# A change to a kernel

A Trainium2 kernel in raw Bass. Each change is traced through the code before it is run; then its result is given, and at the end why.

## The inputs

From the reference program:

~~~python
kernel_name = 'mk_metaformer_d2_conv_nchw256_r2_0f2673'
~~~

The reference program's inputs, by name, type and shape:

~~~text
x: float32 [2, 128, 48, 48]
L0_conv_qkv_w: float32 [384]
L0_conv_qkv_b: float32 [384]
L0_conv_out_w: float32 [128, 128]
L0_conv_pos_table: float32 [225, 8]
L0_ffn_router_w: float32 [8, 128]
L0_ffn_w1: float32 [8, 128, 128]
L0_ffn_b1: float32 [8, 128]
L0_ffn_w2: float32 [8, 128, 128]
L0_ffn_b2: float32 [8, 128]
L1_conv_W1: float32 [1, 1, 9, 1, 1]
L1_conv_W2: float32 [32, 1, 9, 9]
L1_conv_conv1_w: float32 [32, 128]
L1_conv_conv1_b: float32 [32]
L1_conv_conv2_w: float32 [128, 32]
L1_conv_conv2_b: float32 [128]
L1_conv_gn1_g: float32 [32]
L1_conv_gn1_b: float32 [32]
L1_conv_gnm_g: float32 [32]
L1_conv_gnm_b: float32 [32]
L1_conv_gn2_g: float32 [128]
L1_conv_gn2_b: float32 [128]
L1_ffn_gate_w: float32 [128, 16]
L1_ffn_gate_b: float32 [16]
L1_ffn_w1: float32 [16, 128, 256]
L1_ffn_w2: float32 [16, 128, 256]
L1_ffn_w3: float32 [16, 256, 128]
~~~

## The kernel

This version passes the check below. Parts that the changes do not touch are left out, as marked.

~~~python
import concourse.bass as bass
from concourse import mybir
from contextlib import ExitStack
def metaformer_program(nc, x_tok, params, consts, pos_bias, out_wT, conv1_wT, conv2_wT, w2_rows, w1_conv,
                       router_wT, gate_wT, gate_b, moe0_w1, moe0_w2, moe0_b1, moe0_b2, moe1_w12, moe1_w3, out):
    fp32 = mybir.dt.float32
    i32 = mybir.dt.int32
    ALU = mybir.AluOpType
    ACT = mybir.ActivationFunctionType
    AX = mybir.AxisListType.X
    ds = bass.ds
    P = 128
    NB = 2
    IMG = 48
    NT = IMG * IMG
    TT = NT // P
    HEADS, HD, WS, WK = 8, 16, 4, 8
    NW = IMG // WS
    HW_ = NW // 2
    STEPS = 2 * NW
    Q = WS * WS
    KEYS = WK * WK
    GRID = NW + 1
    GROW = GRID * Q
    TG = 3
    NG = TT // TG
    EX = (8, 16)
    RING = 4
    GW = 1
    BITS = 4
    J = -(-((2 * NT + (P - 1) * EX[1]) // P) // RING) * RING
# ... lines 32 to 34 left out
    DN = NB * NG * EX[0]
    DLAG, DRING = 4, 5
    ROWS = EX[0] * TG
# ... lines 38 to 43 left out
    with ctx:
        def sb(name, shape, dt=fp32):
            return ctx.enter_context(nc.sbuf_tensor(name, shape, dt))
        def S(name):
            if name not in names:
                names[name] = ctx.enter_context(nc.semaphore(name))
            return names[name]
        banks = [ctx.enter_context(nc.psum_tensor(f"bank{i}", [P, 512], fp32)) for i in range(8)]
        xs_dram = [nc.dram_tensor(f"sorted_x{b}", (J * P, P), fp32).ap() for b in range(NB)]
        ys_dram = [nc.dram_tensor(f"sorted_y{b}", (J * P, P), fp32).ap() for b in range(NB)]
        xv_dram = [nc.dram_tensor(f"windows{b}", (GRID * GROW, P), fp32).ap() for b in range(NB)]
        comb_dram = [nc.dram_tensor(f"combine{b}", (NG * ROWS, P), fp32).ap() for b in range(NB)]
        XT = [sb(f"residual{b}", [P, TT, P]) for b in range(NB)]
        TN = [sb(f"normed{b}", [P, TT, P]) for b in range(NB)]
        QY = [sb(f"qy{b}", [P, NT]) for b in range(NB)]
        big = sb("padded_or_w12", [P, EX[1] * 512 + 4 * RING * P])
        KG = [big[:, b * GRID * GROW:(b + 1) * GRID * GROW].rearrange("p (y n) -> p y n", n=GROW) for b in range(NB)]
# ... lines 61 to 65 left out
        W12 = big[:, 0:EX[1] * 512].rearrange("p (e h) -> p e h", h=512)
# ... lines 67 to 72 left out
        CM = [sb(f"chan_major{b}", [P, NT]) for b in range(NB)]
# ... lines 74 to 86 left out
        CON = sb("consts", [P, 5 * P + HEADS // 2 + 2 + 32 + 7 * 32 + EMAX + J + TT + RING])
        IDN, TRI, ONE, G2, G8 = (CON[:, k * P:(k + 1) * P] for k in range(5))
# ... lines 89 to 95 left out
        (QW, QB, KW, KB, VW, VB, C1B, N1G, N1B, NMG, NMB, C2B, N2G, N2B) = (PRM[:, k:k + 1] for k in range(14))
# ... lines 97 to 106 left out
        RW = [sb("router_w", [P, EX[0]]), sb("gate_w", [P, EX[1]])]
        GB = sb("gate_b", [P, EX[1]])
        MXS = sb("score_max", [P, 2, HW_])
# ... lines 110 to 116 stand in the diff
        RV4 = sb("route_packed", [P, J // RING])
        EJ = sb("expert_cmp", [P, EMAX * J // 2])
        EPK = [sb(f"experts_of_tiles{b}", [P, WORDS], i32) for b in range(NB)]
        COMB = sb("combine", [P, NG, EX[0], TG])
        POS = [sb(f"slot{b}", [P, 2, TT], i32) for b in range(NB)]
        GATE = [sb(f"gate{b}", [P, 2, TT]) for b in range(NB)]
# ... lines 123 to 133 left out
        CMS = carve(1, 2 * P)[0]
        o = EX[1] * 512
        HB = [big[:, o + k * DG:o + (k + 1) * DG] for k in range(DRING)]
        XG, YG = ([big[:, o + (2 * k + h) * RING * P:o + (2 * k + h + 1) * RING * P].rearrange("p (r c) -> p r c", c=P)
                   for h in range(2)] for k in range(2))
        XS, YS = ([g[h][:, r, :] for h in range(2) for r in range(RING)] for g in (XG, YG))
# ... lines 140 to 144 left out
        def attend(step, n):
            def at(k):
                b, s = divmod(n - k, STEPS)
                return (n - k, b, s // 2) if 0 <= b < NB else None
            step(n % 2, at)
# ... lines 150 to 205 stand in the diff
            eng.wait_ge(S("t_full"), n + 1)
        def t_wait_read(eng, n):
            eng.wait_ge(S(f"t_read{t_banks[n]}"), t_turn[n] + 1)
# ... lines 209 to 214 stand in the diff
                t_wait_read(eng, max(n for n in last if t_banks[n] == k))
        def t_read(ins, n):
# ... lines 217 to 223 stand in the diff
            for k, a in enumerate(srcs):
                ins = nc.tensor.transpose(t_bank(n)[:, k * P:(k + 1) * P], a, IDN)
            ins.then_inc(S("t_full"), 1)
# ... lines 227 to 233 stand in the diff
        def through_buffer(h):
            return (J // RING + 1 - h) // 2
        def ys_free(eng, b, j, r, h):
            if r == 0 and (not isinstance(j, int) or b or j // RING >= 2):
                eng.wait_ge(S(f"ys_out{h}"), (j - RING * h) * (16 // (2 * RING)) + 16 * b * through_buffer(h))
        def gather_part(t):
            return t // TG if t < TT - 1 else NG
        def run(**phases):
            for name, *where in order:
                if name in phases:
                    phases[name](*where)
        def tile_groups(eng, b, step, lag, experts=True):
            E = EX[1]
# ... lines 247 to 275 left out
        def _(sp):
# ... lines 277 to 283 left out
            for dst, src in ((C1W, conv1_wT), (C2W, conv2_wT), (W1C, w1_conv), (RW[0], router_wT), (RW[1], gate_wT), (GB, gate_b)):
                sp.dma_start(dst[:, :], src).then_inc(S("small_in"), 16)
            sp.dma_start(W2R[:, :, :], w2_rows).then_inc(S("small_in"), 16)
# ... lines 287 to 289 left out
            sp.dma_start(B2D[:, :], moe0_b2).then_inc(S("moe0_in"), 16)
            sp.dma_start(W3[:, :, :, :], moe1_w3).then_inc(S("moe1_in"), 16)
# ... lines 292 to 320 stand in the diff
                    src = grid(b)[row + yb][hf:hf + NW].rearrange("(n w x) q c -> w (x q) n c", w=2, x=2)
                    for wl in range(2):
                        p0 = KEYS * wl + 2 * Q * yb
                        sp.dma_start(VT[n % 4][p0:p0 + 2 * Q], src[wl]).then_inc(S(f"v_in{n % 4}"), 16)
            def zero_fill(b):
                v = xs_dram[b].rearrange("(n r p) c -> n p r c", p=P, r=RING)
# ... lines 327 to 333 stand in the diff
                sp.dma_start(CMT[b][0:ROWS, :, :], comb_dram[b].rearrange("(g r) p -> r g p", r=ROWS)).then_inc(S(f"comb_rows{b}"), 16)
            def gates(k):
                b, q = divmod(k, 2 * NG)
                if k >= 3:
                    sp.wait_ge(S("gated"), 4 * (k - 2))
                rows = comb_dram[b][q * 4 * TG:(q + 1) * 4 * TG, :].rearrange("r p -> (r p)")
                sp.dma_start(GB_[k % 3].rearrange("p e n -> p (e n)"), rows.unsqueeze(0).broadcast_to([P, 4 * DG])).then_inc(S(f"gates{k % 3}"), 16)
            def moe(b):
# ... lines 342 to 364 left out
                for q in range(2 * turns, n):
                    if q + 2 < n:
                        load(q + 2, q % 2)
                    elif q == n - 1 and b == 0:
# ... lines 369 to 391 stand in the diff
            moe(0)
            moe(1)
            for b in range(NB):
                for g in range(NG):
                    sp.wait_ge(S("out_ready"), b * NG + g + 1)
                    sp.dma_start(out[b, :, g * TG:(g + 1) * TG, :], XT[b][:, g * TG:(g + 1) * TG, :]).then_inc(S("out_stored"), 16)
            sp.wait_ge(S("out_stored"), 16 * NB * NG)
        @block.gpsimd
        def _(pool):
# ... lines 401 to 440 left out
                nc.gpsimd.tensor_tensor(pn, pe_, RRC[:, hf, :].unsqueeze(2).broadcast_to([P, HW_, KEYS]), ALU.mult).then_inc(S("probs"), 1)
            def att(hf, at):
# ... lines 443 to 449 left out
                if at(-2):
                    queries(*at(-2))
# ... lines 452 to 458 stand in the diff
                    k = n // 4
                    pool.wait_ge(S("gelu"), n + 1)
                    if n % 4 == 0:
                        pool.wait_ge(S(f"gates{k % 3}"), 16 * (k // 3 + 1))
                    nc.gpsimd.tensor_tensor(HB[n % DRING], HB[n % DRING], GB_[k % 3][:, n % 4, :], ALU.mult).then_inc(S("gated"), 1)
            def pad(b):
                if b == 1:
                    pool.wait_ge(S("y_used"), DN)
# ... lines 467 to 488 left out
        def _(pe):
# ... lines 490 to 532 left out
            def att(hf, at):
# ... lines 534 to 539 left out
                if at(-1):
                    scores(*at(-1))
# ... lines 542 to 580 stand in the diff
                        pe.wait_ge(S("gelu"), n - 1)
                    nc.tensor.matmul(banks[HBANK[n % 2]][:, 0:DG], W1E[:, e, :], CM[b][:, g * DG:(g + 1) * DG],
                                     start=True, stop=True).then_inc(S("h_full"), 1)
                def ym(n):
                    gg, e = divmod(n, EX[0])
                    b, g = divmod(gg, NG)
                    acc = banks[YBANK[gg % 2]]
                    pe.wait_ge(S("gated"), n + 1)
# ... lines 589 to 594 stand in the diff
                    for t in range(TG):
                        ins = nc.tensor.matmul(acc[:, t * P:(t + 1) * P], HB[n % DRING][:, t * P:(t + 1) * P], W2E[:, e, :],
                                               start=False, stop=(e == EX[0] - 1 and t == TG - 1))
# ... lines 598 to 602 left out
            def route_b(b):
                E = EX[1]
                pe.wait_ge(S("chosen"), b + 1)
                nc.tensor.matmul(banks[6][:, 0:TT * E], TRI, RT[:, 5, 0:TT * E], start=True, stop=True)
# ... lines 607 to 613 stand in the diff
                def tx(j, r, h):
                    if r == 0:
# ... lines 616 to 618 left out
                    nc.tensor.transpose(banks[r % 2][:, 0:P], XS[h * RING + r], IDN).then_inc(S("x_transposed"), 1)
# ... lines 620 to 648 left out
            def group_stats(name, b):
# ... lines 650 to 653 left out
                nc.tensor.matmul(gn_cols((name, b)), mat, GVB[b][:, 0:2], start=True, stop=True).then_inc(S("gn_sum"), 1)
# ... lines 655 to 661 stand in the diff
                for hh in range(2):
# ... lines 663 to 665 left out
                ins.then_inc(S("conv1"), 1)
            def taps(b, first, last):
                if first == 0:
                    pe.wait_ge(S("hp_ready"), b + 1)
                    if b == 0:
                        pe.wait_ge(S("toeplitz"), 4)
                    else:
                        pe.wait_ge(S("y_read"), NB * NG)
                for m in range(first, last):
                    hh, n = divmod(m, KA * KX)
                    a, kx = divmod(n, KX)
                    ins = nc.tensor.matmul(banks[TAP[b][hh]][:, 0:HALF], TOEP[:, n, :],
                                           HP[b][:, hh * NW // 2 + a:hh * NW // 2 + a + NW // 2, kx:kx + IMG],
                                           start=(n == 0), stop=(n == KA * KX - 1))
                if last == 2 * KA * KX:
                    ins.then_inc(S("conv2"), 1)
            def conv2(b, n):
# ... lines 683 to 690 left out
                nc.tensor.matmul(banks[UP[b][n % k]][:, 0:HALF], C2W[32 * r:32 * r + 32, :], HC[b][32 * r:32 * r + 32, hh, :],
                                 start=True, stop=True).then_inc(S("up"), 1)
# ... lines 693 to 705 stand in the diff
                t_read(nc.scalar.activation(dst[:, g * TG * P:(g + 1) * TG * P], t_bank(n)[:, 0:TG * P], ACT.Copy), n)
            def lna(b, g):
                if b == 0 and g == 0:
                    act.wait_ge(S("q_scaled"), 1)
                n = group_no[("LNA", b, g)]
# ... lines 711 to 717 stand in the diff
                if n >= 2:
                    act.wait_ge(S("probs"), n - 1)
                nc.scalar.activation(PE_[hf], SB_[hf], ACT.Exp).then_inc(S("exps"), 1)
            def outs(n):
                hf = n % 2
                act.wait_ge(S("p_transposed"), n + 1)
# ... lines 724 to 731 left out
            def o_out(n, b, row):
# ... lines 733 to 738 left out
            def y_out(b, row):
                act.wait_ge(S("projected"), row + 1 + b * NW)
                nc.scalar.activation(QY[b][:, :].rearrange("p (r w h q) -> p r w h q", w=HW_, h=2, q=Q)[:, row].rearrange("p w h q -> p h w q"),
                                     banks[1][:, 0:NW * Q].rearrange("p (h w q) -> p h w q", h=2, q=Q), ACT.Copy).then_inc(S("attn_y"), 1)
            def att(hf, at):
# ... lines 744 to 748 left out
                    outs(at(3)[0])
# ... lines 750 to 756 stand in the diff
                    act.wait_ge(S("h_full"), n + 1)
# ... lines 758 to 760 left out
                    nc.scalar.activation(HB[n % DRING], banks[HBANK[n % 2]][:, 0:DG], ACT.Gelu, bias=B1C[:, e:e + 1]).then_inc(S("gelu"), 1)
            def moe(b):
# ... lines 763 to 792 left out
            def conv1(b):
# ... lines 794 to 810 left out
            def conv2(b, n):
# ... lines 812 to 814 left out
                nc.scalar.activation(cm[:, hh * NW * NW // 2:(hh + 1) * NW * NW // 2, r, :],
                                     banks[UP[b][n % len(UP[b])]][:, 0:HALF].rearrange("p (n x) -> p n x", x=WS),
                                     ACT.Identity, bias=C2B).then_inc(S("up_out"), 1)
            def conv_out(b, g):
                norm = gn_coef("XU", b)
                cols = slice(g * DG, (g + 1) * DG)
                nc.scalar.activation(QY[b][:, cols], CM[b][:, cols], ACT.Relu, **norm).then_inc(S("z3_ready"), 1)
            def route_a(l, b, g):
                if l == 1:
# ... lines 824 to 830 stand in the diff
            chain = [0]
            def link(ins):
                chain[0] += 1
                ins.then_inc(S("dve_chain"), 1)
                dve.wait_ge(S("dve_chain"), chain[0])
            tt, ts = nc.vector.tensor_tensor, nc.vector.tensor_scalar
            def tile_stats(b, g):
                for t in range(g * TG, (g + 1) * TG):
                    ins = nc.vector.bn_stats(STT[b][:, t, :], XT[b][:, t, :])
                if g == NG - 1:
# ... lines 841 to 865 stand in the diff
                ts(QS[:, 1:2], QB, HD ** -0.5, None, ALU.mult).then_inc(S("q_scaled"), 1)
                for a in range(2):
                    ins = ts(OWP[:, a, :], OWT[:, :], PAR[:, a:a + 1], None, ALU.mult)
                link(ins)
# ... lines 870 to 875 stand in the diff
                link(nc.vector.tensor_copy(right[:, NW, 0:NW], right[:, NW - 1, 0:NW, :, WS - 1:WS].broadcast_to([P, NW, WS, WS])))
                rows = KG[k].rearrange("p y (x a e) -> p y a x e", a=WS, e=WS)
                nc.vector.tensor_copy(rows[:, NW], rows[:, NW - 1, WS - 1:WS].broadcast_to([P, WS, GRID, WS])).then_inc(S("edge"), 1)
# ... lines 879 to 888 left out
            def sums(n):
# ... lines 890 to 895 left out
                nc.vector.reciprocal(RRC[:, hf, :], RSM[:, hf, :]).then_inc(S("rsum"), 1)
            def att(hf, at):
# ... lines 898 to 901 left out
            def add_group(m, b, g):
# ... lines 903 to 932 stand in the diff
                    link(nc.vector.tensor_reduce(v[2], row(0), AX, ALU.max))
# ... lines 934 to 967 stand in the diff
                if g:
# ... lines 969 to 973 left out
            def slots(b):
                l, E = 1, EX[1]
                c = TT * E
                row, v, over_e, over_t = route_views(l)
# ... lines 978 to 1014 left out
            def moe(b):
# ... lines 1016 to 1020 left out
                def first(j, r):
# ... lines 1022 to 1024 left out
                    tt(HID[r][:, :], SG[r % 2][:, :], banks[2 + r % 2][:, 256:512], ALU.mult).then_inc(S("hid1"), 1)
                def step(j, r, h, expert, load):
# ... lines 1027 to 1029 left out
                    if ok(0):
                        weights(j, r, expert(0))
# ... lines 1032 to 1038 stand in the diff
                for g in range(NG):
                    for part in range(g, g + (2 if g == NG - 1 else 1)):
                        tiles = [t for t in range(g * TG, (g + 1) * TG) if gather_part(t) == part]
                        dve.wait_ge(S(f"gathered{part}"), 16 * 2 * len(tiles) * (b + 1))
                        for k in range(2):
                            for t in tiles:
                                ins = nc.vector.scalar_tensor_tensor(XT[b][:, t, :], G[k][:, t, :], GATE[b][:, k, t:t + 1], XT[b][:, t, :], ALU.mult, ALU.add)
# ... lines 1046 to 1068 left out
            def conv1(b):
# ... lines 1070 to 1075 left out
            def conv2(b):
                dve.wait_ge(S("z_ready"), b + 1)
                dve.wait_ge(S("up_out"), 8 * (b + 1))
                gn(("XU", b), [CM[b][:, k * NT // 6:(k + 1) * NT // 6] for k in range(6)], N2G, N2B)
            def conv_sum(b, g):
# ... lines 1081 to 1089 stand in the diff
    P, E, J, TT = 128, 16, 52, 18
    p = np.arange(P)
# ... lines 1092 to 1100 left out
def kernel(**inputs):
# ... lines 1102 to 1106 left out
    P = 128
# ... lines 1108 to 1114 left out
    index = ((qi - 4 * ky - ty + 7) * 15 + (qj - 4 * kx - tx + 7)).reshape(16, 64)
# ... lines 1116 to 1138 left out
    for name in arrays:
        arrays[name] = np.ascontiguousarray(arrays[name])
        args.append(nc.dram_tensor("in_" + name, arrays[name].shape, _mybir.dt.from_np(arrays[name].dtype), kind="ExternalInput").ap())
    args.append(nc.dram_tensor("out", (2, P, 18, P), _mybir.dt.float32, kind="ExternalOutput").ap())
# ... lines 1143 to 1146 left out
~~~

## The check

Each version is built for the chip and then run in the instruction-level simulator with its race detector on. The run must end, and the outputs must be finite and agree with the reference within bounds. A version can fail by a data race, a semaphore race, a deadlock, NaN or inf, wrong values, a read of memory that it has not written, or a refusal by the build. The simulator fills memory that was never written with NaN and refuses most reads of bytes that still belong to an earlier tile.

## Change 1, to the kernel above

~~~diff
--- before.py
+++ after.py
@@ -110,7 +110,7 @@
         RSM = sb("prob_sum", [P, 2, HW_])
         RRC = sb("prob_rsum", [P, 2, HW_])
         STT = [sb(f"ln_stats{b}", [P, TT, 6]) for b in range(NB)]
-        LNV = sb("ln_values", [P, 6, TT])
+        LNV = [sb(f"ln_values{k}", [P, 7, TT]) for k in range(2)]
         RT = sb("route", [P, 6, EMAX * TT])
         RS = sb("route_small", [P, 8, EMAX])
         RV = sb("route_rows", [P, 4, TT])
@@ -150,56 +150,79 @@
         block = ctx.enter_context(nc.Block())
         def groups(kind, *where):
             return [(kind, *where, g) for g in range(NG)]
-        def spread(first, last, pieces):
-            marks = {}
-            for n, *some in pieces:
-                marks.setdefault(n, []).extend(some)
-            assert all(first <= n < last for n in marks)
-            for n in range(first, last):
-                yield ("D", n)
-                yield from marks.get(n, ())
         def every(start, step, pieces):
             return [(start + int(k * step), piece) for k, piece in enumerate(pieces)]
         def taps(b, first, last):
             return [("XT", b, m, min(m + 3, last)) for m in range(first, last, 3)]
+        def normed(*ln):
+            return [("LN", *ln), ("SQ", *ln), ("LV", *ln), *groups("LT", *ln)]
+        def choice(l, b, first, last):
+            return [("RC", l, b, k) for k in range(first, last)]
         def routing(l, b):
-            return [("LN", "LR", l, b), ("SQ", "LR", l, b), *groups("LT", "LR", l, b), *groups("RT", l, b)]
-        def normed(*ln):
-            return [("LN", *ln), ("SQ", *ln), *groups("LT", *ln)]
-        half = DN // 2
-        early = dict(every(1, 1, [*groups("ST", 1), ("LN", "LNA", 1), ("SQ", "LNA", 1)]) + every(10, 1, groups("LT", "LNA", 1)) + [(17, ("EDGE", 1))])
-        early_t = dict(every(11, 1, groups("LNA", 1)))
-        order = [("PRE",), *groups("ST", 0), *normed("LNA", 0), *groups("LNA", 0), ("EDGE", 0)]
-        for n in range(NB * STEPS + 8):
-            order += [("A", n), *[d[n] for d in (early, early_t) if n in d]]
-        order += [*groups("YA", 0), *routing(0, 0), *groups("AN", "LR", 0, 0)]
-        order += spread(0, 4, [])
-        order += [("RC", 0, 0), ("RE", 0, 0), ("RX", 0), *groups("YA", 1), ("LN", "LR", 0, 1), ("SQ", "LR", 0, 1), *groups("LT", "LR", 0, 1)]
-        order += spread(4, half + DLAG, [
-            *every(10, 1, groups("RT", 0, 1)), *every(12, 4, groups("AN", "LR", 0, 1)),
-            (17, ("RC", 0, 1)), (19, ("RE", 0, 1)), (33, ("RX", 1))])
-        order += normed("XL", 0)
-        order += spread(half + DLAG, DN + DLAG, [
-            *every(58, 1, groups("XG", 0)), *every(60, 3, groups("AN", "XL", 0)),
-            (65, ("XC", 0)), (66, ("XCE", 0), ("GN", "XC", 0)), (69, ("GS", "XC", 0)), (71, ("GQ", "XC", 0)), (73, ("XCH", 0)),
-            *every(75, 1, taps(0, 0, 54)), (93, ("GN", "XM", 0)), (95, ("GS", "XM", 0)), (97, ("GQ", "XM", 0)), (98, ("XMH", 0))])
-        order += [*normed("XL", 1), *[("XU", 0, n) for n in range(8)], ("GN", "XU", 0), ("GS", "XU", 0), ("GQ", "XU", 0),
-                  *groups("XUH", 0), *groups("XG", 1), ("XC", 1), ("XCE", 1), ("GN", "XC", 1), ("GS", "XC", 1), ("GQ", "XC", 1), ("XCH", 1),
-                  *taps(1, 0, 9), *groups("XZ", 0), *groups("AN", "XL", 1), *taps(1, 9, 24),
-                  *routing(1, 0), *taps(1, 24, 36), ("RC", 1, 0), ("RE", 1, 0), *taps(1, 36, 54), ("RS", 0),
-                  ("GN", "XM", 1), ("GS", "XM", 1), ("GQ", "XM", 1), ("XMH", 1), *[("XU", 1, n) for n in range(8)],
-                  ("GN", "XU", 1), ("GS", "XU", 1), ("GQ", "XU", 1), *groups("XUH", 1), *groups("XZ", 1),
-                  *routing(1, 1), ("RC", 1, 1), ("RE", 1, 1), ("RS", 1),
+            return [*normed("LR", l, b), *groups("RT", l, b), ("LG", l, b), ("RC", l, b, 0), ("RE", l, b)]
+        def beside(kind, first, last, pieces):
+            marks = {}
+            for n, piece in pieces:
+                marks.setdefault(n, []).append(piece)
+            assert all(first <= n < last for n in marks)
+            for n in range(first, last):
+                yield (kind, n)
+                yield from marks.get(n, ())
+        half, shared = DN // 2, NB * STEPS
+        order = [("PRE",), *groups("ST", 0), *normed("LNA", 0)]
+        for g in range(NG):
+            order += [("LNA", 0, g), ("KE", 0, g)]
+        order += [("EDGE", 0)]
+        order += beside("A", 0, shared + 8, [
+            *every(0, 0.5, groups("ST", 1)), (2, ("LN", "LNA", 1)), (2, ("SQ", "LNA", 1)), (3, ("LV", "LNA", 1)), *every(3, 1, groups("LT", "LNA", 1)),
+            *every(5, 2, groups("LNA", 1)), *every(6, 2, groups("KE", 1)), (17, ("EDGE", 1)),
+            *every(12, 4, groups("YA", 0)), *every(13, 4, groups("YS", 0)),
+            (34, ("LN", "LR", 0, 0)), (34, ("SQ", "LR", 0, 0)), (35, ("LV", "LR", 0, 0)), *every(36, 1, groups("LT", "LR", 0, 0)),
+            *every(37, 1.5, groups("RT", 0, 0)), (46, ("LG", 0, 0)), (47, ("RC", 0, 0, 0)), (47, ("RE", 0, 0)), *every(48, 1, choice(0, 0, 1, 6)),
+            (53, ("RX", 0)), *every(36, 4, groups("YA", 1)[:5]), *every(37, 4, groups("YS", 1)[:5])])
+        order += [("YA", 1, NG - 1), ("YS", 1, NG - 1), ("LN", "LR", 0, 1)]
+        order += beside("D", 0, half + DLAG, [
+            (3, ("SQ", "LR", 0, 1)), (3, ("LV", "LR", 0, 1)), *every(5, 2, groups("LT", "LR", 0, 1)), *every(7, 2, groups("RT", 0, 1)),
+            *every(2, 4, groups("AN", "LR", 0, 0)), (19, ("LG", 0, 1)), (20, ("RC", 0, 1, 0)), (21, ("RE", 0, 1)), *every(22, 1, choice(0, 1, 1, 6)),
+            (33, ("RX", 1)), *every(28, 4, groups("AN", "LR", 0, 1))])
+        order += [("LN", "XL", 0)]
+        order += beside("D", half + DLAG, DN + DLAG, [
+            (52, ("SQ", "XL", 0)), (52, ("LV", "XL", 0)), *every(53, 1, groups("LT", "XL", 0)), *every(54, 1, groups("XG", 0)),
+            *every(56, 2, groups("AN", "XL", 0)), (61, ("XC", 0)), (62, ("XCE", 0)), (62, ("GN", "XC", 0)), (65, ("GS", "XC", 0)), (67, ("GQ", "XC", 0)),
+            (69, ("XCH", 0)), *every(71, 1, taps(0, 0, 54)), (89, ("GN", "XM", 0)), (91, ("GS", "XM", 0)), (93, ("GQ", "XM", 0)), (95, ("XMH", 0)),
+            *every(96, 1, [("XU", 0, n) for n in range(4)])])
+        order += [*normed("XL", 1), *[("XU", 0, n) for n in range(4, 8)], ("GN", "XU", 0), *groups("XG", 1), ("GS", "XU", 0), ("GQ", "XU", 0),
+                  ("XC", 1), ("XCE", 1), ("GN", "XC", 1), ("GS", "XC", 1), ("GQ", "XC", 1), ("XCH", 1), *groups("XUH", 0),
+                  *taps(1, 0, 9), *groups("XZ", 0), *groups("AN", "XL", 1), *taps(1, 9, 24), *routing(1, 0), *taps(1, 24, 54),
+                  *choice(1, 0, 1, 6), ("GN", "XM", 1), ("GS", "XM", 1), ("RP", 0), ("GQ", "XM", 1), ("XMH", 1), ("RS", 0),
+                  *[("XU", 1, n) for n in range(8)], ("GN", "XU", 1), ("GS", "XU", 1), ("GQ", "XU", 1), *groups("XUH", 1), *groups("XZ", 1),
+                  *routing(1, 1), *choice(1, 1, 1, 6), ("RP", 1), ("RS", 1),
                   *[("M", b) for b in range(NB)], *[("F", b) for b in range(NB)]]
-        group_no = {ph: k for k, ph in enumerate(ph for ph in order if ph[0] in ("LNA", "YA", "RT", "XG", "XZ"))}
+        group_no = {ph: k for k, ph in enumerate(ph for ph in order if ph[0] in ("LNA", "YA", "RT", "LG", "RX", "XG", "XZ"))}
         lns = [ph[1:] for ph in order if ph[0] == "LN"]
         gns = [ph[1:] for ph in order if ph[0] == "GN"]
         normed_by = {"LNA": ("LNA",), "XG": ("XL",), "RT": ("LR",)}
-        in_attention = [ph[0] == "LNA" and ph[1] == 1 for ph in group_no]
+        first_a, last_a = order.index(("A", 0)), order.index(("A", shared + 7))
+        in_attention = [first_a < order.index(ph) < last_a for ph in group_no]
         t_banks = []
         for inside in in_attention:
             t_banks.append(0 if inside or not t_banks else 1 - t_banks[-1])
         t_turn = [t_banks[:n].count(k) for n, k in enumerate(t_banks)]
+        behind_attention = max(n for n, inside in enumerate(in_attention) if inside) + 1
+        def on_act(*ph):
+            *ln, g = ph
+            return ln[0] in ("LNA", "LR", "XL") and not (g % 2 == 0 and tuple(ln) in (("LNA", 0), ("XL", 1), ("LR", 1, 0), ("LR", 1, 1)))
+        lt_of = {k: [ph[1:] for ph in order if ph[0] == "LT" and on_act(*ph[1:]) == k] for k in (False, True)}
+        def ln_set(ln):
+            return LNV[lns.index(ln) % 2]
+        def ln_wait(eng, *ph):
+            k = on_act(*ph)
+            eng.wait_ge(S("ln_done_act" if k else "ln_done_dve"), lt_of[k].index(ph) + 1)
+        def ln_wait_all(eng, *ln):
+            for k in (False, True):
+                mine = [g for g in range(NG) if on_act(*ln, g) == k]
+                if mine:
+                    ln_wait(eng, *ln, mine[-1])
         def t_bank(n):
             return banks[t_banks[n]]
         def t_wait_full(eng, n):
@@ -209,6 +232,8 @@
         def t_wait_bank(eng, n):
             if t_turn[n]:
                 eng.wait_ge(S(f"t_read{t_banks[n]}"), t_turn[n])
+            if n >= behind_attention:
+                eng.wait_ge(S("attn_y"), NB * NW)
         def t_wait_all_read(eng, *ph):
             last = [group_no[(*ph, g)] for g in range(NG)]
             for k in sorted({t_banks[n] for n in last}):
@@ -217,7 +242,7 @@
             ins.then_inc(S(f"t_read{t_banks[n]}"), 1)
         def normed_group(pe, *ph):
             kind, *where, b, g = ph
-            pe.wait_ge(S("ln_done"), lns.index((*normed_by[kind], *where, b)) * NG + g + 1)
+            ln_wait(pe, *normed_by[kind], *where, b, g)
             pe_group(pe, group_no[ph], [TN[b][:, g * TG + k, :] for k in range(TG)])
         def pe_group(pe, n, srcs):
             t_wait_bank(pe, n)
@@ -227,7 +252,7 @@
         C1 = ((6, 7), (2, 3))
         TAP = ((6, 7), (4, 5))
         UP = ((6, 7), (4, 5, 3, 2))
-        HBANK, YBANK, LBANK, XBANK = (2, 3), (4, 5), (7, 2), 6
+        HBANK, YBANK = (2, 3), (4, 5)
         def gn_cols(ph):
             name, b = ph
             return banks[{"XC": C1, "XM": TAP, "XU": UP}[name][b][0]][:, DG:DG + 2]
@@ -292,29 +317,29 @@
             def grid(b):
                 return xv_dram[b].rearrange("(y x n) c -> y x n c", y=GRID, x=GRID)
             def windows_out(b):
-                sp.wait_ge(S("ln_done"), (lns.index(("LNA", b)) + 1) * NG)
+                ln_wait_all(sp, "LNA", b)
                 two = grid(b)[0:NW].rearrange("(g two) x n c -> two g x n c", two=2)
                 tn = TN[b][:, :, :].rearrange("p (g k) c -> p k g c", k=TG)
                 for k, half, x0, p0, p1 in ((0, 0, 0, 0, P), (1, 0, 8, 0, P // 2), (1, 1, 0, P // 2, P), (2, 1, 4, 0, P)):
                     dst = two[half][:, x0:x0 + (p1 - p0) // Q].rearrange("g x n c -> (x n) g c")
                     sp.dma_start(dst, tn[p0:p1, k]).then_inc(S(f"window_rows{b}"), 16)
-            def window_edges(b):
+            def window_right(b):
                 v = grid(b)
                 sp.wait_ge(S(f"window_rows{b}"), 64)
                 right = v[0:NW].rearrange("y x (a e) c -> x y a e c", e=WS)
                 for e in range(WS):
                     sp.dma_start(right[NW][:, :, e], right[NW - 1][:, :, WS - 1]).then_inc(S(f"window_right{b}"), 16)
+            def window_bottom(b):
                 sp.wait_ge(S(f"window_right{b}"), 16 * WS)
-                rows = xv_dram[b].rearrange("(y x a f) c -> y a x (f c)", y=GRID, x=GRID, a=WS)
-                for a in range(WS):
-                    sp.dma_start(rows[NW][a], rows[NW - 1][WS - 1]).then_inc(S(f"window_bottom{b}"), 16)
+                rows = xv_dram[b].rearrange("(y x a f) c -> y x a (f c)", y=GRID, x=GRID, a=WS)
+                sp.dma_start(rows[NW], rows[NW - 1][:, WS - 1:WS].broadcast_to([GRID, WS, WS * P])).then_inc(S(f"window_bottom{b}"), 16)
             def values(n):
                 b, s = divmod(n, STEPS)
                 row, hf = divmod(s, 2)
                 if s == 0:
                     sp.wait_ge(S(f"window_right{b}"), 16 * WS)
                 if s == STEPS - 2:
-                    sp.wait_ge(S(f"window_bottom{b}"), 16 * WS)
+                    sp.wait_ge(S(f"window_bottom{b}"), 16)
                 if n >= 4:
                     sp.wait_ge(S("weighed"), n - 3)
                 for yb in range(2):
@@ -327,7 +352,7 @@
                 for n in range(J // RING):
                     sp.dma_start(v[n], ZER[:, :].rearrange("p (r c) -> p r c", c=P)).then_inc(S(f"sorted_zero{b}"), 16)
             def combine_rows(b):
-                sp.wait_ge(S("comb_out"), b + 1)
+                t_wait_read(sp, group_no[("RX", b)])
                 sp.dma_start(comb_dram[b][0:P, :], CMS[:, 0:P]).then_inc(S(f"comb_stored{b}"), 16)
                 sp.dma_start(comb_dram[b][P:NG * ROWS, :], CMS[0:NG * ROWS - P, P:2 * P]).then_inc(S(f"comb_stored{b}"), 16)
                 sp.wait_ge(S(f"comb_stored{b}"), 32)
@@ -369,23 +394,33 @@
                         load_first(1)
                     store(q, q % 2)
             windows_out(0)
-            window_edges(0)
+            window_right(0)
             for n in range(NB * STEPS):
-                if n == STEPS - 4:
+                values(n)
+                if n == 3:
+                    window_bottom(0)
+                if n == 8:
                     windows_out(1)
-                if n == STEPS - 2:
-                    window_edges(1)
-                values(n)
+                if n == 10:
+                    window_right(1)
+                if n == 13:
+                    window_bottom(1)
+            combine_rows(0)
+            sp.wait_ge(S("probs"), NB * STEPS)
+            gates(0)
+            sp.wait_ge(S("p_transposed"), NB * STEPS)
+            gates(1)
+            sp.wait_ge(S("weighed"), NB * STEPS)
+            gates(2)
             sp.wait_ge(S("attn_y"), NB * NW)
             sp.wait_ge(S("scores"), NB * STEPS)
-            sp.wait_ge(S("weighed"), NB * STEPS)
-            sp.dma_start(W12, moe1_w12).then_inc(S("moe1_in"), 16)
-            combine_rows(0)
-            for k in range(10):
+            for k in range(3, 4 * NG):
                 gates(k)
-            combine_rows(1)
-            for k in range(10, 4 * NG):
-                gates(k)
+                if k - 3 < EX[1] // 2:
+                    e = 2 * (k - 3)
+                    sp.dma_start(W12[:, e:e + 2], moe1_w12[:, e:e + 2]).then_inc(S("moe1_in"), 16)
+                if k == 2 * NG - 1:
+                    combine_rows(1)
             sp.wait_ge(S("zeros_set"), 1)
             for b in range(NB):
                 zero_fill(b)
@@ -452,7 +487,7 @@
             def add_normed(*ph):
                 *ln, g = ph
                 b, tiles = ln[-1], slice(g * TG, (g + 1) * TG)
-                pool.wait_ge(S("ln_done"), lns.index(tuple(ln)) * NG + g + 1)
+                ln_wait(pool, *ph)
                 nc.gpsimd.tensor_tensor(XT[b][:, tiles, :], XT[b][:, tiles, :], TN[b][:, tiles, :], ALU.add).then_inc(S(f"normed_added{b}"), 1)
             def dense(n):
                 if n < DN:
@@ -542,39 +577,31 @@
                 if at(4):
                     weigh(at(4)[0])
             def attended(b, g):
-                if g == 0:
-                    pe.wait_ge(S("attn_y"), NB * NW)
+                pe.wait_ge(S("attn_y"), b * NW + 2 * g + 2)
                 pe_group(pe, group_no[("YA", b, g)], [QY[b][:, (g * TG + k) * P:(g * TG + k + 1) * P] for k in range(TG)])
-            def route_a(l, b, g):
-                E = EX[l]
-                if g == 0:
-                    if l == 0 and b == 0:
-                        pe.wait_ge(S("small_in"), 16 * 7)
-                    elif l == 0:
-                        pe.wait_ge(S("logit_shift"), 1)
-                def logits(g):
-                    t_wait_read(pe, group_no[("RT", l, b, g)])
-                    for t in range(g * TG, (g + 1) * TG):
-                        ins = nc.tensor.matmul(banks[LBANK[l]][:, t * E:(t + 1) * E], CM[b][:, t * P:(t + 1) * P], RW[l][:, :], start=True, stop=True)
-                    return ins
-                normed_group(pe, "RT", l, b, g)
-                if g:
-                    logits(g - 1)
-                if g == NG - 1:
-                    logits(g).then_inc(S("logits"), 1)
+            def logits(l, b):
+                E, n = EX[l], group_no[("LG", l, b)]
+                if l == 0 and b == 0:
+                    pe.wait_ge(S("small_in"), 16 * 7)
+                t_wait_all_read(pe, "RT", l, b)
+                t_wait_bank(pe, n)
+                for t in range(TT):
+                    ins = nc.tensor.matmul(t_bank(n)[:, t * E:(t + 1) * E], CM[b][:, t * P:(t + 1) * P], RW[l][:, :], start=True, stop=True)
+                ins.then_inc(S("t_full"), 1)
             def comb_rows(b):
+                n = group_no[("RX", b)]
                 pe.wait_ge(S("comb_set"), b + 1)
-                if b:
-                    pe.wait_ge(S("comb_out"), b)
+                t_wait_bank(pe, n)
                 c = COMB[:, :, :, :].rearrange("p g e t -> p (g e t)")
-                nc.tensor.transpose(banks[XBANK][:, 0:P], c[:, 0:P], IDN)
-                nc.tensor.transpose(banks[XBANK][0:NG * ROWS - P, P:2 * P], c[:, P:NG * ROWS], IDN).then_inc(S("comb_t"), 1)
+                nc.tensor.transpose(t_bank(n)[:, 0:P], c[:, 0:P], IDN)
+                nc.tensor.transpose(t_bank(n)[0:NG * ROWS - P, P:2 * P], c[:, P:NG * ROWS], IDN).then_inc(S("t_full"), 1)
             def dense(n):
                 def hid(n):
                     b, m = divmod(n, NG * EX[0])
                     g, e = divmod(m, EX[0])
                     if n == 0:
                         pe.wait_ge(S("moe0_in"), 64)
+                        pe.wait_ge(S("biased"), NB * STEPS)
                     if e == 0:
                         t_wait_read(pe, group_no[("RT", 0, b, g)])
                     if n >= 2:
@@ -589,6 +616,7 @@
                     if e == 0:
                         if g == 0:
                             pe.wait_ge(S(f"comb_rows{b}"), 16)
+                            pe.wait_ge(S("pt_out"), NB * STEPS)
                         if gg >= 2:
                             pe.wait_ge(S("y_read"), gg - 1)
                         nc.tensor.matmul(acc[:, 0:DG], CMT[b][0:ROWS, g, :], B2D[:, :], start=True, stop=False)
@@ -607,7 +635,7 @@
                 nc.tensor.matmul(banks[7][:, 0:TT * E], ONE, RT[:, 5, 0:TT * E], start=True, stop=True).then_inc(S("prefix"), 1)
             def moe(b):
                 if b == 0:
-                    pe.wait_ge(S("moe1_in"), 32)
+                    pe.wait_ge(S("moe1_in"), 16 * (1 + EX[1] // 2))
                     for k in range(NB):
                         t_wait_all_read(pe, "RT", 1, k)
                 pe.wait_ge(S(f"experts{b}"), 1)
@@ -655,7 +683,7 @@
             def conv1(b):
                 t_wait_all_read(pe, "XG", b)
                 if b == 0:
-                    pe.wait_ge(S("comb_out"), NB)
+                    pe.wait_ge(S("o_out"), NB * STEPS)
                 else:
                     pe.wait_ge(S("gelu"), DN)
                 xin = QY[b][:, :].rearrange("p (n y x) -> p n y x", y=WS, x=WS)
@@ -693,13 +721,26 @@
             def conv_sum(b, g):
                 pe.wait_ge(S("z3_ready"), b * NG + g + 1)
                 pe_group(pe, group_no[("XZ", b, g)], [QY[b][:, (g * TG + k) * P:(g * TG + k + 1) * P] for k in range(TG)])
-            run(LNA=lambda *w: normed_group(pe, "LNA", *w), A=lambda n: attend(att, n), YA=attended, RT=route_a, RX=comb_rows, D=dense, RS=route_b, M=moe,
-                XG=lambda *w: normed_group(pe, "XG", *w), XC=conv1, XT=taps, GS=group_stats, XU=conv2, XZ=conv_sum)
+            run(LNA=lambda *w: normed_group(pe, "LNA", *w), A=lambda n: attend(att, n), YA=attended, RT=lambda *w: normed_group(pe, "RT", *w), LG=logits, RX=comb_rows,
+                D=dense, RP=route_b, M=moe, XG=lambda *w: normed_group(pe, "XG", *w), XC=conv1, XT=taps, GS=group_stats, XU=conv2, XZ=conv_sum)
         @block.scalar
         def _(act):
             def sqrt_of(*ph):
                 act.wait_ge(S("ln_var"), lns.index(ph) + 1)
-                nc.scalar.activation(LNV[:, 4, :], LNV[:, 3, :], ACT.Sqrt).then_inc(S("ln_std"), 1)
+                lv = ln_set(ph)
+                nc.scalar.activation(lv[:, 4, :], lv[:, 3, :], ACT.Sqrt).then_inc(S("ln_std"), 1)
+            def normalize(*ph):
+                *ln, g = ph
+                ln, b = tuple(ln), ln[-1]
+                if not on_act(*ph):
+                    return
+                lv = ln_set(ln)
+                act.wait_ge(S("ln_coef"), lns.index(ln) + 1)
+                if ln == ("LR", 0, b):
+                    act.wait_ge(S(f"window_rows{b}"), 64)
+                for t in range(g * TG, (g + 1) * TG):
+                    ins = nc.scalar.activation(TN[b][:, t, :], XT[b][:, t, :], ACT.Identity, bias=lv[:, 6, t:t + 1], scale=lv[:, 5, t:t + 1])
+                ins.then_inc(S("ln_done_act"), 1)
             def evac(dst, *ph):
                 n, g = group_no[ph], ph[-1]
                 t_wait_full(act, n)
@@ -711,7 +752,6 @@
                 t_wait_full(act, n)
                 src = t_bank(n)[:, 0:TG * P]
                 nc.scalar.activation(QY[b][:, g * TG * P:(g + 1) * TG * P], src, ACT.Identity, bias=QS[:, 1:2], scale=QS[:, 0:1]).then_inc(S("q_ready"), 1)
-                t_read(nc.scalar.activation(KG[b][:, 2 * g:2 * g + 2, 0:NW * Q], src.rearrange("p (v n) -> p v n", v=2), ACT.Identity, bias=KB, scale=KW), n)
             def expo(n):
                 hf = n % 2
                 act.wait_ge(S("shifted"), n + 1)
@@ -750,7 +790,10 @@
                 if hf == 0 and at(8):
                     y_out(*at(8)[1:])
             def logit_exp(l, b):
-                act.wait_ge(S("logit_shift"), l * NB + b + 1)
+                if l == 0:
+                    t_wait_read(act, group_no[("LG", l, b)])
+                else:
+                    act.wait_ge(S("logit_shift"), b + 1)
                 nc.scalar.activation(RT[:, 1, 0:TT * EX[l]], RT[:, 0, 0:TT * EX[l]], ACT.Exp).then_inc(S("logit_exp"), 1)
             def dense(n):
                 if n < DN:
@@ -824,7 +867,7 @@
                     act.wait_ge(S("z3_ready"), (b + 1) * NG)
                 evac(CM[b], "RT", l, b, g)
             act.wait_ge(S("consts_in"), 64)
-            run(SQ=sqrt_of, LNA=lna, A=lambda n: attend(att, n), RT=route_a, RE=logit_exp, D=dense, M=moe,
+            run(SQ=sqrt_of, LT=normalize, LNA=lna, A=lambda n: attend(att, n), RT=route_a, RE=logit_exp, D=dense, M=moe,
                 XG=lambda b, g: evac(QY[b], "XG", b, g), XCE=conv1, GQ=gn_sqrt, XCH=conv_padded, XMH=conv_mid, XU=conv2, XUH=conv_out)
         @block.vector
         def _(dve):
@@ -841,25 +884,30 @@
                     link(ins)
             def layer_norm(*ph):
                 b, eps = ph[-1], 1e-5 if ph[0] == "LR" else 1e-6
+                n, lv = lns.index(ph), ln_set(ph)
+                if n >= 2:
+                    ln_wait_all(dve, *lns[n - 2])
                 me, ve, mo, vo = (STT[b][:, :, k] for k in (1, 2, 4, 5))
-                tt(LNV[:, 0, :], me, mo, ALU.add)
-                tt(LNV[:, 1, :], me, mo, ALU.subtract)
-                link(tt(LNV[:, 2, :], ve, vo, ALU.add))
-                ts(LNV[:, 0, :], LNV[:, 0, :], 0.5, None, ALU.mult)
-                link(tt(LNV[:, 1, :], LNV[:, 1, :], LNV[:, 1, :], ALU.mult))
-                link(nc.vector.scalar_tensor_tensor(LNV[:, 3, :], LNV[:, 1, :], float(P // 4), LNV[:, 2, :], ALU.mult, ALU.add))
-                ts(LNV[:, 3, :], LNV[:, 3, :], 1.0 / P, eps, ALU.mult, ALU.add).then_inc(S("ln_var"), 1)
+                tt(lv[:, 0, :], me, mo, ALU.add)
+                tt(lv[:, 1, :], me, mo, ALU.subtract)
+                link(tt(lv[:, 2, :], ve, vo, ALU.add))
+                ts(lv[:, 0, :], lv[:, 0, :], 0.5, None, ALU.mult)
+                link(tt(lv[:, 1, :], lv[:, 1, :], lv[:, 1, :], ALU.mult))
+                link(nc.vector.scalar_tensor_tensor(lv[:, 3, :], lv[:, 1, :], float(P // 4), lv[:, 2, :], ALU.mult, ALU.add))
+                ts(lv[:, 3, :], lv[:, 3, :], 1.0 / P, eps, ALU.mult, ALU.add).then_inc(S("ln_var"), 1)
+            def coefficients(*ph):
+                lv = ln_set(ph)
+                dve.wait_ge(S("ln_std"), lns.index(ph) + 1)
+                link(nc.vector.reciprocal(lv[:, 5, :], lv[:, 4, :]))
+                nc.vector.scalar_tensor_tensor(lv[:, 6, :], lv[:, 0, :], -1.0, lv[:, 5, :], ALU.mult, ALU.mult).then_inc(S("ln_coef"), 1)
             def normalize(*ph):
                 *ln, g = ph
-                ln, b = tuple(ln), ln[-1]
-                if g == 0:
-                    dve.wait_ge(S("ln_std"), lns.index(ln) + 1)
-                    if ln == ("LR", 0, b):
-                        dve.wait_ge(S(f"window_rows{b}"), 64)
-                    link(nc.vector.reciprocal(LNV[:, 5, :], LNV[:, 4, :]))
+                b, lv = ln[-1], ln_set(tuple(ln))
+                if on_act(*ph):
+                    return
                 for t in range(g * TG, (g + 1) * TG):
-                    ins = ts(TN[b][:, t, :], XT[b][:, t, :], LNV[:, 0, t:t + 1], LNV[:, 5, t:t + 1], ALU.subtract, ALU.mult)
-                ins.then_inc(S("ln_done"), 1)
+                    ins = ts(TN[b][:, t, :], XT[b][:, t, :], lv[:, 0, t:t + 1], lv[:, 5, t:t + 1], ALU.subtract, ALU.mult)
+                ins.then_inc(S("ln_done_dve"), 1)
             def prepare():
                 dve.wait_ge(S("consts_in"), 64)
                 ts(QS[:, 0:1], QW, HD ** -0.5, None, ALU.mult)
@@ -870,6 +918,10 @@
             def first_stats(b, g):
                 dve.wait_ge(S(f"x_in{b}"), 16)
                 tile_stats(b, g)
+            def keys(b, g):
+                n = group_no[("LNA", b, g)]
+                dve.wait_ge(S("q_ready"), b * NG + g + 1)
+                t_read(ts(KG[b][:, 2 * g:2 * g + 2, 0:NW * Q], t_bank(n)[:, 0:TG * P].rearrange("p (v n) -> p v n", v=2), KW, KB, ALU.mult, ALU.add), n)
             def edges(k):
                 t_wait_all_read(dve, "LNA", k)
                 right = KG[k].rearrange("p y (x a e) -> p x y a e", a=WS, e=WS)
@@ -903,30 +955,38 @@
                 t_wait_full(dve, m)
                 xt = XT[b][:, g * TG:(g + 1) * TG, :]
                 t_read(tt(xt, xt, t_bank(m)[:, 0:TG * P].rearrange("p (t c) -> p t c", c=P), ALU.add), m)
-                t_wait_read(dve, m)
-                tile_stats(b, g)
             def attended(b, g):
                 add_group(group_no[("YA", b, g)], b, g)
+            def attended_stats(b, g):
+                t_wait_read(dve, group_no[("YA", b, g)])
+                tile_stats(b, g)
             def route_views(l):
                 E = EX[l]
                 return (lambda k: RT[:, k, 0:TT * E].rearrange("p (t e) -> p t e", e=E), [RV[:, k, :] for k in range(4)],
                         lambda v: v.unsqueeze(2).broadcast_to([P, TT, E]), lambda v: v.unsqueeze(1).broadcast_to([P, TT, E]))
-            def choose(l, b):
+            def choose(l, b, piece):
                 E, n = EX[l], l * NB + b
                 c = TT * E
                 row, v, over_e, over_t = route_views(l)
-                dve.wait_ge(S("logits"), n + 1)
-                lg = banks[LBANK[l]][:, 0:c].rearrange("p (t e) -> p t e", e=E)
-                if l:
-                    link(tt(row(0), lg, over_t(GB[:, :]), ALU.add))
-                    lg = row(0)
-                link(nc.vector.tensor_reduce(v[0], lg, AX, ALU.max))
-                tt(row(0), lg, over_e(v[0]), ALU.subtract).then_inc(S("logit_shift"), 1)
-                dve.wait_ge(S("logit_exp"), n + 1)
-                link(nc.vector.tensor_reduce(v[0], row(1), AX, ALU.add))
-                link(nc.vector.reciprocal(v[1], v[0]))
-                link(tt(row(1), row(1), over_e(v[1]), ALU.mult))
-                for k in range(2):
+                if piece == 0:
+                    m = group_no[("LG", l, b)]
+                    t_wait_full(dve, m)
+                    lg = t_bank(m)[:, 0:c].rearrange("p (t e) -> p t e", e=E)
+                    if l == 0:
+                        link(nc.vector.tensor_reduce(v[0], lg, AX, ALU.max))
+                        t_read(tt(row(0), lg, over_e(v[0]), ALU.subtract), m)
+                    else:
+                        t_read(tt(row(0), lg, over_t(GB[:, :]), ALU.add), m)
+                        t_wait_read(dve, m)
+                        link(nc.vector.tensor_reduce(v[0], row(0), AX, ALU.max))
+                        tt(row(0), row(0), over_e(v[0]), ALU.subtract).then_inc(S("logit_shift"), 1)
+                if piece == 1:
+                    dve.wait_ge(S("logit_exp"), n + 1)
+                    link(nc.vector.tensor_reduce(v[0], row(1), AX, ALU.add))
+                    link(nc.vector.reciprocal(v[1], v[0]))
+                    link(tt(row(1), row(1), over_e(v[1]), ALU.mult))
+                if piece in (2, 3):
+                    k = piece - 2
                     link(nc.vector.tensor_reduce(v[k], row(1), AX, ALU.max))
                     link(tt(row(0), row(1), over_e(v[k]), ALU.is_equal))
                     link(tt(row(0), row(0), over_t(REV[:, 0:E]), ALU.mult))
@@ -934,34 +994,36 @@
                     link(tt(row(2 + k), row(0), over_e(v[2]), ALU.is_equal))
                     if k == 0:
                         link(nc.vector.scalar_tensor_tensor(row(1), row(2), -2.0, row(1), ALU.mult, ALU.add))
-                if l:
-                    tt(row(5), row(2), row(3), ALU.add).then_inc(S("chosen"), 1)
-                link(tt(v[2], v[0], v[1], ALU.add))
-                if l == 0:
-                    link(nc.vector.tensor_scalar_max(v[2], v[2], 1e-12))
-                link(nc.vector.reciprocal(v[3], v[2]))
-                tt(GATE[b][:, 0, :], v[0], v[3], ALU.mult)
-                ins = tt(GATE[b][:, 1, :], v[1], v[3], ALU.mult)
-                if l == 0:
-                    link(ins)
+                if piece == 4:
+                    if l:
+                        tt(row(5), row(2), row(3), ALU.add).then_inc(S("chosen"), 1)
+                    link(tt(v[2], v[0], v[1], ALU.add))
+                    if l == 0:
+                        link(nc.vector.tensor_scalar_max(v[2], v[2], 1e-12))
+                    link(nc.vector.reciprocal(v[3], v[2]))
+                    tt(GATE[b][:, 0, :], v[0], v[3], ALU.mult)
+                    ins = tt(GATE[b][:, 1, :], v[1], v[3], ALU.mult)
+                    if l == 0:
+                        link(ins)
+                if piece == 5 and l == 0:
                     tt(row(0), row(2), over_e(GATE[b][:, 0, :]), ALU.mult)
                     link(tt(row(1), row(3), over_e(GATE[b][:, 1, :]), ALU.mult))
                     parts = [RT[:, k, 0:c].rearrange("p (g t e) -> p g t e", e=E, t=TG) for k in range(2)]
                     tt(COMB[:, :, :, :].rearrange("p g e t -> p g t e"), parts[0], parts[1], ALU.add).then_inc(S("comb_set"), 1)
             def comb_rows(b):
-                dve.wait_ge(S("comb_t"), b + 1)
+                m = group_no[("RX", b)]
+                t_wait_full(dve, m)
                 if b:
                     dve.wait_ge(S("comb_stored0"), 32)
                 n = NG * ROWS - P
-                nc.vector.tensor_copy(CMS[:, 0:P], banks[XBANK][:, 0:P])
-                nc.vector.tensor_copy(CMS[0:n, P:2 * P], banks[XBANK][0:n, P:2 * P]).then_inc(S("comb_out"), 1)
+                link(nc.vector.tensor_copy(CMS[:, 0:P], t_bank(m)[:, 0:P]))
+                t_read(nc.vector.tensor_copy(CMS[0:n, P:2 * P], t_bank(m)[0:n, P:2 * P]), m)
             def dense(n):
                 if n >= DLAG and (n - DLAG) % EX[0] == EX[0] - 1:
                     added((n - DLAG) // EX[0])
             def added(gg):
                 b, g = divmod(gg, NG)
-                if g == 0:
-                    dve.wait_ge(S(f"normed_added{b}"), NG)
+                dve.wait_ge(S(f"normed_added{b}"), g + 1)
                 dve.wait_ge(S("y_used"), EX[0] * (gg + 1))
                 xt = XT[b][:, g * TG:(g + 1) * TG, :]
                 tt(xt, xt, banks[YBANK[gg % 2]][:, 0:DG].rearrange("p (t c) -> p t c", c=P), ALU.add).then_inc(S("y_read"), 1)
@@ -1032,7 +1094,7 @@
                     if ok(2):
                         first(j - 2, (r + 2) % RING)
                 if b == 0:
-                    dve.wait_ge(S("moe1_in"), 32)
+                    dve.wait_ge(S("moe1_in"), 16 * (1 + EX[1] // 2))
                 dve.wait_ge(S(f"experts{b}"), 1)
                 tile_groups(dve, b, step, 4)
             def combine(b):
@@ -1081,9 +1143,11 @@
                 if g == 0:
                     dve.wait_ge(S(f"normed_added{b}"), 2 * NG)
                 add_group(group_no[("XZ", b, g)], b, g)
+                t_wait_read(dve, group_no[("XZ", b, g)])
+                tile_stats(b, g)
             def group_norm(name, b):
                 {"XC": conv1, "XM": conv_mid, "XU": conv2}[name](b)
-            run(PRE=prepare, ST=first_stats, LN=layer_norm, LT=normalize, EDGE=edges, A=lambda n: attend(att, n), YA=attended, RC=choose, RX=comb_rows, D=dense, RS=slots, M=moe,
+            run(PRE=prepare, ST=first_stats, LN=layer_norm, LV=coefficients, LT=normalize, KE=keys, EDGE=edges, A=lambda n: attend(att, n), YA=attended, YS=attended_stats, RC=choose, RX=comb_rows, D=dense, RS=slots, M=moe,
                 GN=group_norm, XZ=conv_sum, F=combine)
 def constants():
     import numpy as np
~~~

### Trace

1. The hunks in order.
- `LNV` becomes two tensors of 7 rows, 576 more bytes per partition.
- The `order` schedule is rewritten. `LV`, `KE`, `YS`, `LG`, `RP` and pieces of `RC` are new, and much of routing moves into attention. `group_no` gains `LG` and `RX`, so these use banks 0/1 by turns. `on_act` splits `ln_done` into `ln_done_act` and `ln_done_dve`.
- `t_wait_bank` gains an `attn_y` wait. `LBANK` and `XBANK` go.
- SP: `window_edges` is split, the bottom rows become one DMA, `W12` loads in 8 parts, and `gates` and `combine_rows` move.
- Pool: `add_normed` waits through `ln_wait`.
- PE: `attended` waits per group; `logits`, `comb_rows`, `dense` and `conv1` get new waits.
- ACT: `normalize` is added and the `KG` write is removed.
- DVE: `coefficients`, `keys`, `attended_stats`, a pieced `choose`, and a per-group `normed_added` wait.

2. LN sets. `lns` is LNA0, LNA1, LR00, LR01, XL0, XL1, LR10, LR11, so set 0 serves numbers 0, 2, 4, 6. Can number 2 overwrite coefficients that ACT still reads? `if n >= 2: ln_wait_all(dve, *lns[n - 2])` waits for the last group of each engine. ACT's `Sqrt` into row 4 follows `ln_var`, so the old row 4 readers are done too. Rows 5 and 6 are written before `ln_coef` fires; row 5 is linked. ACT takes `scale` and `bias` as `[P,1]` pointers, which the Trainium skill's ScalarE page gives as legal. Row 6 is -mean*rstd with row 0 as the mean, so both engines compute (x-mean)*rstd.

3. Done counts. `lt_of` keeps program order per engine and each `normalize` increments once per group, so `index + 1` is exact. LNA0 has g 0, 2, 4 on DVE and 1, 3, 5 on ACT; `ln_wait_all` takes 4 and 5. LR with l = 0 is wholly on ACT, where the `window_rows` wait stands before `TN` is overwritten.

4. Overwriting `TN` and `XT`. LR00 rewrites `TN[0]`, whose earlier PE reads precede ACT's `lna` waits on `t_full`. XL rewrites `TN[b]` after the pool read it: `added` waits `normed_added` at g+1, all six before `LN XL`, and ACT waits `ln_coef`. For XL1 on DVE, PE's RT reads precede LG, whose `t_full` DVE waited for. YA's write to `XT[0]` follows ACT's LNA0 reads because `keys` waits `q_ready`, incremented later on ACT's queue. AN writes a group of `XT` only after `ln_wait`.

5. Keys on DVE. ACT reads the bank for `QY` and increments `q_ready`; DVE reads the same bank only at `b*NG+g+1`, so the two never read it together (such a pair is a collision by the PSUM page of the Trainium skill). `t_read` then comes from DVE. Shape: 384 columns split as v=2 by 192, matching `2*g:2*g+2, 0:NW*Q`. `edges` waits `t_wait_all_read`, closing the same-engine read after write.

6. Turns of bank 0. At step 11 LNA1 g3 transposes; at 12 the pieces list puts KE g3 before YA0 g0; 13 has LNA1 g4, 14 KE g4, 15 LNA1 g5, 16 KE g5 then YA0 g1. Read order equals `group_no` order, and PE waits for the previous turn each time. RT at 37, 38, 40, 41, 43, 44, YA1 at 36, 40, 44, 48, 52, LG at 46 and RX at 53 follow the same protocol. Does a mixed ACT/DVE `t_read0` race? Each increment follows a `t_full` that PE gives only after the previous count.

7. YA during attention. `y_out` for row r of b=0 runs at step 8+2r. YA0 g needs row 2g+1, step 10+4g, and stands at 12+4g. For b=1 the row comes at 34+4g and YA stands at 36+4g; g=5 stands after step 55. No cycle. After attention, bank 1 is entered only after `attn_y` reaches 24.

8. Normalization placement. ST1 falls at 0,0,1,1,2,2, and LN LNA1 follows at 2, SQ at 2, LV at 3. YS0 ends at 33, LN LR00 at 34. YS1 g5 precedes LN LR01. `added(5)` is at D 51, LN XL0 right after. AN LR00 at D 2+4g precedes `added(g)` at 11+8g; AN LR01 at 28+4g precedes 59+8g. These close.

9. `choose`. For l=0 ACT's `Exp` waits the LG `t_read`, fired by the DVE write of row 0. Piece 1 waits `logit_exp` n+1; RE order is (0,0),(0,1),(1,0),(1,1), matching `l*NB+b`. For l=1 DVE waits its own `t_read` before reducing, and `logit_shift` counts 1 and 2, matching `b+1`. Does `Exp` for b=1 overwrite row 1 in use? It waits for a DVE increment issued after piece 5 of b=0. RP0 and RS0 precede `RC` of (1,1), so row 5 and `RV` are safe.

10. RX. COMB is 288 columns; the second transpose yields 32 partitions, as `NG*ROWS-P` = 144-128 = 16 would give instead if ROWS*NG were 144. With EX[0]=8, TG=3, ROWS is 24 and NG*ROWS is 144, so COMB has 144 columns and 16 is right; the 288 was wrong.
CMS is written at step 53, earlier than before. Its carving is left out. DVE waits RX's `t_full`, and PE issued that after its last `weigh` at step 51, so buffers PE consumed by then are free. The second RX waits `comb_stored0`.

11. SP. `window_bottom`: source `[13,1,512]` broadcast to `[13,4,512]`, destination the same, one increment of 16, wait 16. It follows `window_right` 64, and `values` for s=22 waits for it. `windows_out(1)` after `values(8)` waits LNA1, done around step 8; `values(9)` serves weigh 9 at step 13, so no cycle. `combine_rows(1)` after gate 11 needs `gated` 36, reachable before RX1's rows are needed at ym 48. `gates(12)` follows it.

12. `W12`. k=3..10 gives e=0,2,..,14: eight DMAs, plus W3, 16*9, equal to `16 * (1 + EX[1] // 2)`. KG (5408 columns) lies inside W12's 8192, and the loads follow `scores` and `attn_y`. Gates 0, 1, 2 land in carved buffers after `probs`, `p_transposed` and `weighed`; the mapping is left out, and the waits grow with the stage.

13. PSUM elsewhere. `hid` waits `biased`, the first `ym` waits `pt_out`, `conv1` waits `o_out`; these increments lie in left-out lines. MoE uses banks 0/1: PE has already waited `chosen` 2 in RP1, which follows the LG reads. RP1's banks 6/7 follow slots of b=0 through the same wait.

14. Moved conv pieces. XU0 n=0..3 at D 96 to 99 follows XMH at 95, and `CM[0]` was last read by `hid` 47, whose `h_full` ACT has passed.

15. Every suspicion that printed lines decide has closed. The riskiest new access is ACT's read of LN rows 5 and 6 beside DVE's next layer norm, closed by `ln_wait_all(dve, *lns[n - 2])`. The remaining doubt is the left-out carving under early gates and CMS. The forecast is a pass.

Verdict before the run: it passes the check (chance of passing: 83 in 100).

### Result

The version passed the check. It also gave the right result on a Trainium2 chip.

## Why change 1 passed

A near version deadlocked:

~~~text
DeadlockException: Deadlock detected!
simulate(): machine quiescent with 44 timeline(s) still parked — deadlock:
  core 0 I-1010: parked on SemWait { wait: SyncWait { sync_type: semaphore, id: 155, ant_name: Some("gelu"), wait_mode: sem_ge_imm, wait_value: Some(22), wait_reg: None }, receive_overhead_ns: 35 }
  core 0 I-364: parked on SemWait { wait: SyncWait { sync_type: semaphore, id: 129, ant_name: Some("gated"), wait_mode: sem_ge_imm, wait_value: Some(24), wait_reg: None }, receive_overhead_ns: 0 }
[cut]
~~~

From that version to this one:

~~~diff
--- before.py
+++ after.py
@@ -1024,6 +1024,5 @@
             def added(gg):
                 b, g = divmod(gg, NG)
-                if g == 0:
-                    dve.wait_ge(S(f"normed_added{b}"), NG)
+                dve.wait_ge(S(f"normed_added{b}"), g + 1)
                 dve.wait_ge(S("y_used"), EX[0] * (gg + 1))
                 xt = XT[b][:, g * TG:(g + 1) * TG, :]
~~~

The easiest place to break was the first residual add of the dense stage. The change moves image 0's layer 0 `AN` pieces inside it: `*every(2, 4, groups("AN", "LR", 0, 0))` puts Pool's adds at D 2, 6, 10, 14, 18 and 22. DVE reaches `added(0)` at D 11.

With the near version's `if g == 0` wait for `NG`, which is 6, `added(0)` needs the add at D 22. PE's `ym(16)`, at D 20, waits `y_read` 1, which only `added(0)` gives. Hidden products stop after 20, so `gelu` stops at 21. Pool's `dense(21)` parks on `gelu` 22, short of the sixth add. The message shows `gelu` 22. Its `gated` 24 matches `gates(8)`, which waits `4 * (8 - 2)`. The engines are likely Pool and SP, since the message names none.

`dve.wait_ge(S(f"normed_added{b}"), g + 1)` breaks the cycle: group g's Pool add stands at D 2+4g and its DVE add at 11+8g. For image 1 these are 28+4g and 59+8g. One Pool increment per group, in group order, makes the count name the group.

The rule is from the code: a wait may not need an increment that is queued behind work depending on that wait. In the earlier kernel all six image 0 adds stood before D 0, so waiting for six was harmless.

The trace in hindsight. The forecast was right. Step 8 decided it, with "AN LR00 at D 2+4g precedes `added(g)` at 11+8g"; step 4 noted the g+1 wait. Neither followed the loop through `y_read`, `h_full` and `gelu`, and step 15 ranked the layer norm rows as the riskiest access instead.

Step 10 opens falsely with "COMB is 288 columns; the second transpose yields 32 partitions": the values are 144 and 16, which the same step then sets right.

Steps 10, 12 and 13 rested on left-out carving, gate buffers and increments. The simulator pass found no fault there, and the chip run gave the right result; the left-out lines themselves stay unread.

To carry over. When a producer's increments are spread through a pipelined stage, check each wait's count against the position of the last increment it needs, and whether that producer's earlier work depends on the waiter; a wait for the whole set can then deadlock where a per-group count does not.
